# A change to a kernel

A Trainium2 kernel in raw Bass for eight cores. Each change is traced through the code before it is run; then its result is given, and at the end why.

## The inputs

From the reference program:

~~~python
kernel_name = 'mk_sandwich_d1_jaxref_2048_ee11a4'
def setup_inputs(seed: int = 0):
    np.random.seed(seed)
    _w = jnp.asarray
    def _L0_attn_setup():
        import jax, jax.numpy as jnp
        import numpy as np
        B, T, C = (4, 4096, 2048)
        def _scan_op(a, bb):
            g_i, v_i = a
            g_j, v_j = bb
            return (g_j * g_i, g_j * v_i + v_j)
        key = jax.random.key(seed)
        k1, k2 = jax.random.split(key)
        x = jax.random.normal(k1, (B, T, C), dtype=jnp.float32)
        W = jax.random.normal(k2, (2 * C, C), dtype=jnp.float32) * (1.0 / np.sqrt(C))
        b = jnp.zeros((2 * C,), dtype=jnp.float32)
        return {'x': x, 'W': W, 'b': b}
    _L0_attn_in = _L0_attn_setup()
    def _L0_ffn_setup():
        import jax, jax.numpy as jnp
        import numpy as np
        B, S, D, H = (8, 4096, 2048, 5120)
        def ternarize_weight(w):
            abs_mean = jnp.maximum(jnp.mean(jnp.abs(w)), 1e-05)
            thr = 0.7 * abs_mean
            one = jnp.ones((), dtype=w.dtype)
            q = jnp.where(w > thr, one, jnp.where(w < -thr, -one, jnp.zeros((), dtype=w.dtype)))
            return w + jax.lax.stop_gradient(q * abs_mean - w)
        key = jax.random.key(seed)
        k1, k2, k3 = jax.random.split(key, 3)
        x = jax.random.normal(k1, (B, S, D), dtype=jnp.float32)
        w_fc = jax.random.normal(k2, (H, D), dtype=jnp.float32) / np.sqrt(D).astype(np.float32)
        w_proj = jax.random.normal(k3, (D, H), dtype=jnp.float32) / np.sqrt(H).astype(np.float32)
        return {'x': x, 'w_fc': w_fc, 'w_proj': w_proj}
    _L0_ffn_in = _L0_ffn_setup()
    _d = {
        "L0_attn_x": _L0_attn_in["x"],
        "L0_attn_W": _L0_attn_in["W"],
        "L0_attn_b": _L0_attn_in["b"],
        "L0_ffn_w_fc": _L0_ffn_in["w_fc"],
        "L0_ffn_w_proj": _L0_ffn_in["w_proj"],
    }
    _x0 = _d["L0_attn_x"]
    _d["L0_attn_x"] = jax.random.normal(jax.random.fold_in(jax.random.key(seed), 1), (16, 2048, 2048), dtype=_x0.dtype)
    del _x0
    return _d
~~~

## The kernel

This version passes the check below. Parts that the changes do not touch are left out, as marked.

~~~python
import contextlib
import numpy as np
import concourse.bass as bass
import concourse.mybir as mybir
from concourse.bass_utils import run_bass_kernel_spmd
F32 = mybir.dt.float32
BF16 = mybir.dt.bfloat16
FP8 = mybir.dt.float8e4
AF = mybir.ActivationFunctionType
ALU = mybir.AluOpType
AX = mybir.AxisListType
T, C, D, H = 4096, 2048, 4096, 5120
SEQ = 2048
EPS = 1e-5
P = 128
KC = C // P
NP = C // P
CHA = 256
NA = T // CHA
TA = CHA // P
CHF = 512
NF = T // CHF
TF = CHF // P
HT = H // P
NCB = C // 512
HG = 2
NW = 5
NST = 4
NPC = 5
HH = HT // 2
NS = 14
NZ = 7
QDT = FP8
class Line:
    def __init__(self, sem):
        self.sem, self.n, self.todo, self.seen = sem, 0, [], {}
    def wait(self, *marks):
        for m in marks:
            if m is None:
                continue
            if isinstance(m, list):
                self.wait(*m)
                continue
            sem, v = m
            if self.seen.get(sem.name, 0) >= v:
                continue
            self.seen[sem.name] = v
            self.todo.append(lambda e, sem=sem, v=v: e.wait_ge(sem, v))
    def do(self, f, *marks):
        self.wait(*marks)
        self.n += 1
        sem = self.sem
        self.todo.append(lambda e: f(e).then_inc(sem, 1))
        return (sem, self.n)
    def quiet(self, f, *marks):
        self.wait(*marks)
        self.todo.append(f)
    def dma(self, slot, f, *marks):
        self.wait(*marks)
        slot.n += 16
        sem, n = slot.sem, slot.n
        self.todo.append(lambda e: f(e).then_inc(sem, 16))
        return (sem, n)
    def play(self, e):
        for f in self.todo:
            f(e)
class Slot:
    def __init__(self, sem):
        self.sem, self.n = sem, 0
class op:
    @staticmethod
    def activation(*a, **k):
        return lambda e: e.activation(*a, **k)
    @staticmethod
    def bn_aggr(*a, **k):
        return lambda e: e.bn_aggr(*a, **k)
    @staticmethod
    def bn_stats(*a, **k):
        return lambda e: e.bn_stats(*a, **k)
    @staticmethod
    def copy(*a, **k):
        return lambda e: e.copy(*a, **k)
    @staticmethod
    def dma_start(*a, **k):
        return lambda e: e.dma_start(*a, **k)
    @staticmethod
    def matmul(*a, **k):
        return lambda e: e.matmul(*a, **k)
    @staticmethod
    def memset(*a, **k):
        return lambda e: e.memset(*a, **k)
    @staticmethod
    def scalar_tensor_tensor(*a, **k):
        return lambda e: e.scalar_tensor_tensor(*a, **k)
    @staticmethod
    def tensor_copy(*a, **k):
        return lambda e: e.tensor_copy(*a, **k)
    @staticmethod
    def tensor_reduce(*a, **k):
        return lambda e: e.tensor_reduce(*a, **k)
    @staticmethod
    def tensor_scalar(*a, **k):
        return lambda e: e.tensor_scalar(*a, **k)
    @staticmethod
    def tensor_tensor(*a, **k):
        return lambda e: e.tensor_tensor(*a, **k)
    @staticmethod
    def tensor_tensor_scan(*a, **k):
        return lambda e: e.tensor_tensor_scan(*a, **k)
    @staticmethod
    def transpose(*a, **k):
        return lambda e: e.transpose(*a, **k)
def build_program():
    nc = bass.Bass("TRN2", target_bir_lowering=False)
    x_d = nc.dram_tensor("x", [T // P, P, C], F32, kind="ExternalInput").ap()
    w_d = nc.dram_tensor("W", [NP, 2, 2, P, 8 * P], F32, kind="ExternalInput").ap()
    bT_d = nc.dram_tensor("bT", [P, D // P], F32, kind="ExternalInput").ap()
    wfc_d = nc.dram_tensor("wfc", [HT, 2, P, 8 * P], F32, kind="ExternalInput").ap()
    wpj_d = nc.dram_tensor("wpj", [2, HH, 2, P, 2 * 512], F32, kind="ExternalInput").ap()
    id32_d = nc.dram_tensor("id32", [P, P], F32, kind="ExternalInput").ap()
    out_d = nc.dram_tensor("out", [T // P, P, C], F32, kind="ExternalOutput").ap()
    x1_d = nc.dram_tensor("x1_s", [T // P, P, C], F32).ap()
    qfc_d = nc.dram_tensor("qfc_s", [HT, P, KC * P], QDT).ap()
    xh_d = nc.dram_tensor("xh_s", [T // P, P, C], BF16).ap()
    w7_d = nc.dram_tensor("w7_s", [7, P, 2, HH, 512], QDT).ap()
    h_d = nc.dram_tensor("h_s", [T // P, P, HT * P], BF16).ap()
    est = contextlib.ExitStack()
    sem = lambda n: est.enter_context(nc.semaphore(n))
    slots = lambda n, k: [Slot(sem(f"{n}{i}")) for i in range(k)]
    with est:
        PE, DVE, ACT, POOL, SP = (Line(sem("s_" + n)) for n in ("pe", "dve", "act", "pool", "sp"))
        def sb(stack, n, s, d):
            return stack.enter_context(nc.sbuf_tensor(n, s, d))
        bT = sb(est, "bT_sb", [P, D // P], F32)
        id32 = sb(est, "id32_sb", [P, P], F32)
        mhalf = sb(est, "mhalf", [P, 1], F32)
        def columns(name, names, w):
            t = sb(est, name, [P, w * len(names)], F32)
            return {n: t[:, w * i:w * i + w] for i, n in enumerate(names)}
        amc = columns("amc", ("am_fc", "thr_fc", "nthr_fc", "am_pj", "thr_pj", "nthr_pj", "amsq_pj", "red"), 1)
        acc = sb(est, "acc", [P, 80], F32)
        st1 = sb(est, "st1", [P, 24], F32)
        st2 = sb(est, "st2", [P, 24], F32)
        st4 = [st1, st2]
        sm = columns("sm", ("mv1", "mv2", "mv3", "mv4"), 2)
        s1 = columns("s1", ("ve1", "rs1", "nm1", "ve2", "rs2", "ve3", "rs3", "nm3", "ve4", "rs4", "sc4", "bs4"), 1)
        nm2 = sb(est, "nm2", [P, T // P], F32)
        cm = contextlib.ExitStack()
        xin = sb(cm, "xin", [P, C], F32)
        xn = sb(cm, "xn", [P, C], BF16)
        slab = [sb(cm, f"slab{i}", [P, 1024], F32) for i in range(3)]
        xr = sb(cm, "xr", [P, C], F32)
        qst = [sb(cm, f"qst{i}", [P, 1024], QDT) for i in range(3)]
        xn3 = sb(cm, "xn3", [P, C], BF16)
        cm.close()
        cp = contextlib.ExitStack()
        xb = [sb(cp, f"xb{i}", [P, C // 2], F32) for i in range(2)]
        y = [sb(cp, f"y{i}", [P, C], F32) for i in range(2)]
        hs1 = sb(cp, "hs1", [P, HH, P], BF16)
        pc_b = [sb(cp, f"pc{i}", [P, HH, P], BF16) for i in range(3, NPC)]
        cp.close()
        cw = contextlib.ExitStack()
        sb(cw, "gap0", [P, 12 * 1024], FP8)
        xr2 = sb(cw, "xr2", [P, C], F32)
        sb(cw, "gap1", [P, 12 * 1024], FP8)
        NX = 4
        hTx = sb(cw, "hTx", [P, NX, CHA], F32)
        cw.close()
        cf = contextlib.ExitStack()
        wx1 = sb(cf, "wx1", [P, 4, 3, 1024], QDT)
        sb(cf, "gap2", [P, 12 * 1024], FP8)
        hst_b = [sb(cf, f"hst_b{i}", [P, TF, HG, P], BF16) for i in range(NST)]
        wx2 = sb(cf, "wx2", [P, 1, 3, 1024], QDT)
        cf.close()
        sb(est, "below", [P, 39 * 1024], FP8)
        psA = [est.enter_context(nc.psum_tensor(f"psA{i}", [P, 512], F32)) for i in range(4)]
        psB = est.enter_context(nc.psum_tensor("psB", [P, 2048], F32))
        bankA = [t[:, :] for t in psA]
        bankB = [psB[:, i * 512:(i + 1) * 512] for i in range(4)]
        ra = contextlib.ExitStack()
        wt = sb(ra, "wt", [P, NP, 2, KC * P], BF16)
        xnT = [sb(ra, f"xnT{i}", [P, KC, CHA], BF16) for i in range(2)]
        gt = [sb(ra, f"gt{i}", [P, CHA], F32) for i in range(2)]
        NHT = 21
        hTr = sb(ra, "hTr", [P, NHT, CHA], F32)
        ra.close()
        rf = contextlib.ExitStack()
        xn1T0 = sb(rf, "xn1T0", [P, KC, CHF], BF16)
        zb = [sb(rf, f"zb{i}", [P, CHF], F32) for i in range(NZ)]
        wq = sb(rf, "wq", [P, HT, KC * P], QDT)
        xn1T1 = sb(rf, "xn1T1", [P, KC, CHF], BF16)
        q4 = [sb(rf, f"q4_{i}", [P, 4, 512], QDT) for i in range(2)]
        q5 = [sb(rf, f"q5_{i}", [P, 5, 512], QDT) for i in range(2)]
        tx = sb(rf, "tx", [P, KC // 2, CHF // 2], BF16)
        wx0 = sb(rf, "wx0", [P, 9, 3, 1024], QDT)
        rf.close()
        xn1T = [xn1T0, xn1T1]
        wx = [t[:, g] for t, n in ((wx0, 9), (wx1, 4), (wx2, 1)) for g in range(n)]
        rh = contextlib.ExitStack()
        sb(rh, "gap3", [P, 126 * 1024], FP8)
        hst_a = [sb(rh, f"hst_a{i}", [P, TF, HG, P], BF16) for i in range(NST)]
        rh.close()
        rp = contextlib.ExitStack()
        pc = [sb(rp, f"pc{i}", [P, HH, P], BF16) for i in range(3)] + pc_b
        hs0 = sb(rp, "hs0", [P, HH, P], BF16)
        w7 = {}
        w7_half = lambda m, c: w7.__setitem__((m, c), sb(rp, f"w7_{m}{c}", [P, HH, 512], QDT))
        w7_half(6, 1)
        for m in (3, 4, 1, 2):
            w7_half(m, 0)
            w7_half(m, 1)
        w7_half(6, 0)
        sb(rp, "gap4", [P, 6 * 1024], FP8)
        for m in (5, 7):
            w7_half(m, 0)
            w7_half(m, 1)
        rp.close()
        hsum = [hs0, hs1]
        d_c = slots("d_c", 1)[0]
        d_xh = slots("d_xh", 1)[0]
        d_w = slots("d_slab", NW)
        d_xin = slots("d_xin", 1)[0]
        d_tr = slots("d_tr", 2)
        d_xr = slots("d_xr", 2)
        d_xb = slots("d_xb", 2)
        d_st = slots("d_st", 2)
        d_q7 = slots("d_q7", 2)
        d_q = slots("d_q", 3)
        d_wq = slots("d_wq", 10)
        d_wp = slots("d_wp", 7)
        d_hs = slots("d_hs", NST)
        d_pc = slots("d_pc", NPC)
        SP.dma(d_c, op.dma_start(out=bT[:, :], in_=bT_d[:, :]))
        t_const = SP.dma(d_c, op.dma_start(out=id32[:, :], in_=id32_d[:, :]))
        t_half = DVE.do(op.memset(mhalf[:, :], -0.5))
        ring = {"at": 0, "of": 4}
        bank_free = {("A", i): None for i in range(4)} | {("B", i): None for i in range(4)}
        wt_read = {}
        x1_mark = {}
        def next_bank():
            n = ring["at"] % ring["of"]
            ring["at"] += 1
            return ("AB"[n // 4], n % 4), (bankA + bankB)[n]
        xnT_mark = {k: [] for k in range(NA)}
        xnT_free = [None, None]
        xn1T_mark = {q: [] for q in range(NF)}
        xn1T_free = [None, None]
        free = {"xin": None, "xn": None, "nm1": None, "rs1": None, "rs2": None,
                "xn3": None, "nm3": None, "rs3": None, "xr": None, "rs4": None, "sc4": None, "bs4": None}
        def ln_stats(src, t_in):
            for j in range(4):
                t = DVE.do(op.bn_stats(st1[:, 6 * j:6 * j + 6], src[:, 512 * j:512 * j + 512]), t_in)
            t = DVE.do(op.bn_aggr(sm["mv1"][:, :], st1[:, :]), t, free["nm1"])
            t = DVE.do(op.tensor_scalar(out=s1["ve1"][:, :], in0=sm["mv1"][:, 1:2], scalar1=EPS,
                                        scalar2=None, op0=ALU.add), t)
            return POOL.do(op.tensor_tensor(out=s1["rs1"][:, :], in0=s1["ve1"][:, :], in1=mhalf[:, :],
                                            op=ALU.pow), t, t_half, free["rs1"])
        def ln_norm(src, t_rs):
            t = DVE.do(op.scalar_tensor_tensor(
                out=s1["nm1"][:, :], in0=sm["mv1"][:, 0:1], scalar=-1.0, in1=s1["rs1"][:, :],
                op0=ALU.mult, op1=ALU.mult), t_rs, free["rs1"])
            t = ACT.do(op.activation(out=xn[:, :], in_=src[:, :], func=AF.Identity,
                                     bias=s1["nm1"][:, :], scale=s1["rs1"][:, :]), t, free["xn"])
            free["nm1"] = free["rs1"] = t
            return t
        def ln_transpose(n, t):
            k, tt = divmod(n, TA)
            t = SP.dma(d_tr[k % 2], op.dma_start(out=xnT[k % 2][:, :, tt * P:(tt + 1) * P], in_=xn[:, :],
                                                 transpose=True), t, xnT_free[k % 2])
            free["xn"] = t
            xnT_mark[k].append(t)
        def ln_load(n):
            return SP.dma(d_xin, op.dma_start(out=xin[:, :], in_=x_d[n]), free["xin"])
        def rows():
            t_in = ln_load(TA)
            yield
            for n in range(TA, T // P):
                t = ln_stats(xin, t_in)
                yield
                t = ln_norm(xin, t)
                free["xin"] = t
                yield
                if n + 1 < T // P:
                    t_in = ln_load(n + 1)
                yield
                ln_transpose(n, t)
                yield
        xh_mark = {}
        def x3_load(q, tiles=range(TF)):
            for tt in tiles:
                n = q * TF + tt
                xn1T_mark[q].append(SP.dma(d_tr[q % 2], op.dma_start(
                    out=xn1T[q % 2][:, :, tt * P:(tt + 1) * P], in_=xh_d[n], transpose=True),
                    xh_mark[n], xn1T_free[q % 2]))
        qfc_mark = {}
        stage = [s[:, :] for s in slab] + [xr[:, 0:1024], xr[:, 1024:2048]]
        slab_free = [None] * NW
        q_free = [None] * 3
        nslab = [0]
        def slab_load(src, n=3):
            i = nslab[0] % n
            nslab[0] += 1
            t = SP.dma(d_w[i], op.dma_start(out=stage[i], in_=src), slab_free[i])
            return i, t
        acc_free, acc_end = [None], [None]
        phase = [""]
        half = [False]
        def abs_pass(srcs):
            phase[0] = "abs"
            ahead = []
            for n in range(len(srcs)):
                while len(ahead) < min(3, len(srcs) - n):
                    ahead.append(slab_load(srcs[n + len(ahead)]))
                i, t = ahead.pop(0)
                acc_end[0] = slab_free[i] = ACT.do(op.activation(out=stage[i], in_=stage[i], func=AF.Abs,
                                                    accum_out=acc[:, n:n + 1]), t, acc_free[0])
                yield
        def tern_pass(srcs, thr, nthr, dst, marks, share):
            phase[0] = "tern"
            ahead = []
            def lower(n, i, t):
                k = n % 3
                if share:
                    t = ACT.do(op.activation(out=qst[k][:, :], in_=stage[i], func=AF.Sign, scale=1.0 - 2.0 ** -24,
                                             bias=thr, saturate=False), t, q_free[k])
                return t
            def store(n, t):
                q_free[n % 3] = marks[n] = SP.dma(d_q[n % 3], op.dma_start(out=dst(n), in_=qst[n % 3][:, :]), t)
            low = done = None
            for n in range(len(srcs)):
                if done is not None:
                    store(n - 1, done)
                while len(ahead) < min(3, len(srcs) - n):
                    ahead.append(slab_load(srcs[n + len(ahead)]))
                i, t = ahead.pop(0)
                k = n % 3
                if share and low is not None:
                    t = DVE.do(op.scalar_tensor_tensor(
                        out=qst[k][:, :], in0=stage[i], scalar=thr, in1=qst[k][:, :],
                        op0=ALU.is_gt, op1=ALU.min, saturate=False), low)
                else:
                    t = DVE.do(op.tensor_scalar(
                        out=qst[k][:, :], in0=stage[i], scalar1=nthr, scalar2=-1.0,
                        op0=ALU.is_lt, op1=ALU.mult, saturate=False), t, q_free[k])
                    t = DVE.do(op.scalar_tensor_tensor(
                        out=qst[k][:, :], in0=stage[i], scalar=thr, in1=qst[k][:, :],
                        op0=ALU.is_gt, op1=ALU.add, saturate=False), t)
                slab_free[i] = done = t
                half[0] = True
                yield
                half[0] = False
                if ahead:
# ... lines 353 to 355 left out
        def mean_abs(n, am, thr, nthr):
# ... lines 357 to 359 left out
            ones = stage[0][:, 0:P]
            t = DVE.do(op.memset(ones, 1.0), slab_free[0])
            yield
            yield
            yield
            key, bank = next_bank()
            slab_free[0] = t = PE.do(op.matmul(bank[:, 0:1], ones, amc["red"][:, :], start=True, stop=True),
                                     t, bank_free[key])
            yield
# ... lines 369 to 377 left out
        def prep_fc():
            fcs = [wfc_d[ht, k] for ht in range(HT) for k in range(2)]
            yield from abs_pass(fcs)
            yield from mean_abs(80, "am_fc", "thr_fc", "nthr_fc")
            yield from tern_pass(fcs, amc["thr_fc"][:, :], amc["nthr_fc"][:, :],
                                 lambda n: qfc_d[n // 2][:, (n % 2) * 1024:(n % 2 + 1) * 1024], qfc_mark, True)
        q7_free = [[], []]
        q7_done = []
        def prep_pj(start):
# ... lines 387 to 395 left out
            def q4_half(n):
                return q4[(n // 2) % 2][:, 2 * (n % 2):2 * (n % 2) + 2, :].rearrange("p a n -> p (a n)")
            def lower(n, i, t):
                return ACT.do(op.activation(out=q4_half(n), in_=stage[i], func=AF.Sign, scale=1.0 - 2.0 ** -24,
                                            bias=amc["thr_pj"][:, :], saturate=False), t, *q7_free[(n // 2) % 2])
            def store(u, t):
                k, c, g = u % 2, u // HH, u % HH
                SP.dma(d_q7[k], op.dma_start(out=w7_d[0:2, :, c, g, :].rearrange("a p n -> p a n"),
                                             in_=q4[k][:, 0::3, :]), t)
                q7_free[k] = [SP.dma(d_q7[k], op.dma_start(
                    out=w7_d[2:7, :, c, g, :].rearrange("a p n -> p a n"), in_=q5[k][:, :, :]), t)]
            done = low = None
            for n in range(len(pjs)):
                if done is not None:
                    store(n // 2 - 1, done)
                    done = None
# ... lines 412 to 415 left out
                dst = q4_half(n)
                if low is None:
                    low = lower(n, i, t)
                t = DVE.do(op.scalar_tensor_tensor(
                    out=dst, in0=stage[i], scalar=amc["thr_pj"][:, :], in1=dst,
                    op0=ALU.is_gt, op1=ALU.min, saturate=False), low)
                slab_free[i] = t
                half[0] = True
                yield
                half[0] = False
# ... lines 426 to 439 left out
        w_ahead = []
        def w_prefetch(n, depth):
            while len(w_ahead) < min(depth, len(w_todo) - n):
                a = w_todo[n + len(w_ahead)]
                w_ahead.append(slab_load(w_d[a[0], a[1], a[2]], NW))
        def w_load():
            for n, (j, r, k) in enumerate(w_todo):
                w_prefetch(n, NW)
                i, t = w_ahead.pop(0)
                dst = wt[:, j, r, k * 1024:(k + 1) * 1024]
                if r == 0:
                    t = DVE.do(op.tensor_copy(out=dst, in_=stage[i]), t)
                else:
                    t = ACT.do(op.copy(out=dst, in_=stage[i]), t)
                slab_free[i] = t
                w_mark[j, r, k] = t
                if k == 1:
                    yield
        hT_mark = {}
        hT_free = [None] * (NHT + NX)
        gt_free = [None, None]
        gt_at, ngt = {}, [0]
        def hid(k, j):
            n = k * NP + j
            return NHT + n if n < NX else (n - NX) % NHT
        def hT(k, j, a, b):
            i = hid(k, j)
            return hTr[:, i, a:b] if i < NHT else hTx[:, i - NHT, a:b]
        def gemm1(k, j):
            key, bank = next_bank()
            PE.wait(bank_free[key], *xnT_mark[k])
            for role in range(2):
                if k == 0:
                    PE.wait(w_mark[j, role, 0], w_mark[j, role, 1])
                for ct in range(KC):
                    f = op.matmul(
                        bank[:, role * CHA:(role + 1) * CHA], wt[:, j, role, ct * P:(ct + 1) * P],
                        xnT[k % 2][:, ct, :], start=(ct == 0), stop=(ct == KC - 1))
                    if role == 1 and ct == KC - 1:
                        t = PE.do(f)
                    else:
                        PE.quiet(f)
            wt_read[j] = t
            if j == NP - 1:
                xnT_free[k % 2] = t
            return key, bank, t
        def scan(k, j, key, bank, t):
            n, i = ngt[0] % 2, hid(k, j)
            ngt[0] += 1
            if k % (SEQ // CHA) == 0:
                init, t0 = 0.0, None
            else:
                init, t0 = hT(k - 1, j, CHA - 1, CHA), hT_mark[k - 1, j]
            ACT.do(op.activation(out=gt[n][:, :], in_=bank[:, 0:CHA], func=AF.Sigmoid,
                                 bias=bT[:, j:j + 1]), t, t_const, gt_free[n])
            t = ACT.do(op.activation(out=hT(k, j, 0, CHA), in_=bank[:, CHA:2 * CHA], func=AF.Tanh,
                                     bias=bT[:, NP + j:NP + j + 1]), hT_free[i])
            bank_free[key] = t
            t = DVE.do(op.tensor_tensor_scan(
# ... lines 499 to 502 left out
        t_trans = {}
        def trans(k, tt, pairs):
            for j in pairs:
                i = hid(k, j)
                PE.wait(hT_mark[k, j], *(bank_free["B", b] for b in range(4)), t_const)
                t = PE.do(op.transpose(
                    psB[:, j * P:(j + 1) * P], hT(k, j, tt * P, (tt + 1) * P), id32[:, :]))
                t_trans[k, tt] = t
                if tt == TA - 1:
                    hT_free[i] = t
        class Back:
            def __init__(self, k):
                self.k, self.t, self.buf, self.t_x = k, {}, {}, {}
            def x(self, tt):
                row = self.k * TA + tt
                other = self.k == 0 and tt == 1
                self.buf[tt] = xr2 if other else xr
                before = slab_free[0:2] if other else [free["xr"], slab_free[3], slab_free[4]]
                self.t_x[tt] = POOL.dma(d_xr[other], op.dma_start(out=self.buf[tt][:, :], in_=x_d[row]), *before)
            def s(self, tt):
                for j in range(4):
                    tb = DVE.do(op.bn_stats(st2[:, 6 * j:6 * j + 6], psB[:, 512 * j:512 * j + 512]),
                                t_trans[self.k, tt])
                t = DVE.do(op.bn_aggr(sm["mv2"][:, :], st2[:, :]), tb)
                t = DVE.do(op.tensor_scalar(out=s1["ve2"][:, :], in0=sm["mv2"][:, 1:2], scalar1=EPS,
                                            scalar2=None, op0=ALU.add), t)
                self.t[tt] = POOL.do(op.tensor_tensor(out=s1["rs2"][:, :], in0=s1["ve2"][:, :], in1=mhalf[:, :],
                                                      op=ALU.pow), t, t_half, free["rs2"])
            def t_(self, tt):
                buf = self.buf[tt]
                row = self.k * TA + tt
                self.tn = DVE.do(op.scalar_tensor_tensor(
                    out=nm2[:, row:row + 1], in0=sm["mv2"][:, 0:1], scalar=-1.0, in1=s1["rs2"][:, :],
                    op0=ALU.mult, op1=ALU.mult), self.t[tt])
                t = DVE.do(op.scalar_tensor_tensor(
                    out=buf[:, :], in0=psB[:, :], scalar=s1["rs2"][:, :], in1=buf[:, :],
                    op0=ALU.mult, op1=ALU.add), self.t_x[tt])
                for b in range(4):
                    bank_free["B", b] = t
                free["rs2"] = self.t[tt] = t
                x1_mark[row] = POOL.dma(d_st[buf is xr2], op.dma_start(out=x1_d[row], in_=buf[:, :]), t)
            def s3(self, tt):
                for j in range(4):
                    t = DVE.do(op.bn_stats(st2[:, 6 * j:6 * j + 6], self.buf[tt][:, 512 * j:512 * j + 512]), self.t[tt])
                t = DVE.do(op.bn_aggr(sm["mv3"][:, :], st2[:, :]), t, free["nm3"])
                t = DVE.do(op.tensor_scalar(out=s1["ve3"][:, :], in0=sm["mv3"][:, 1:2], scalar1=EPS,
                                            scalar2=None, op0=ALU.add), t)
                self.t[tt] = POOL.do(op.tensor_tensor(out=s1["rs3"][:, :], in0=s1["ve3"][:, :], in1=mhalf[:, :],
                                                      op=ALU.pow), t, t_half, free["rs3"])
            def n3(self, tt):
                row, buf = self.k * TA + tt, self.buf[tt]
                t = DVE.do(op.scalar_tensor_tensor(
                    out=s1["nm3"][:, :], in0=sm["mv3"][:, 0:1], scalar=-1.0, in1=s1["rs3"][:, :],
                    op0=ALU.mult, op1=ALU.mult), self.t[tt], free["rs3"])
                t = ACT.do(op.activation(out=xn3[:, :], in_=buf[:, :], func=AF.Identity,
                                         bias=s1["nm3"][:, :], scale=s1["rs3"][:, :]), t, free["xn3"])
                free["nm3"] = free["rs3"] = t
                free["xn3"] = xh_mark[row] = POOL.dma(d_xh, op.dma_start(out=xh_d[row], in_=xn3[:, :]), t)
                if buf is xr2:
                    slab_free[0] = slab_free[1] = [x1_mark[row], t]
                else:
                    free["xr"] = [x1_mark[row], t]
        wq_mark = {}
        hst_free = [[] for _ in range(NST)]
# ... lines 567 to 571 left out
        def wq_load(g):
            wq_mark[g] = SP.dma(
                d_wq[g], op.dma_start(out=wq[:, 4 * g:4 * g + 4, :], in_=qfc_d[4 * g:4 * g + 4].rearrange("a p c -> p a c")),
                wt_read[4 + g], *(qfc_mark[8 * g + m] for m in range(8)))
        def z_next():
            i = nz[0] % NZ
            nz[0] += 1
            return i
        def hst_next():
            i = nhst[0] % NST
            nhst[0] += 1
            return i
        def hst_of(q, i):
            return (hst_b if q else hst_a)[i]
        def h_store(q, i, ht, t):
            m = POOL.dma(d_hs[i], op.dma_start(
                out=h_d[q * TF:(q + 1) * TF, :, ht * P:(ht + HG) * P].rearrange("a p c -> p a c"),
                in_=hst_of(q, i)[:, :, :, :].rearrange("p a s b -> p a (s b)")), t)
            hst_free[i] = [m]
            h_mark[q].append(m)
        at = {}
        def fc(q, ht):
            key, bank = next_bank()
            PE.wait(bank_free[key], wq_mark[ht // 4], *xn1T_mark[q])
            for ct in range(KC):
                f = op.matmul(bank, wq[:, ht, ct * P:(ct + 1) * P], xn1T[q % 2][:, ct, :],
                              start=(ct == 0), stop=(ct == KC - 1))
                if ct == KC - 1:
                    t = PE.do(f)
                else:
                    PE.quiet(f)
            fc_read[ht] = t
            z = z_next()
            t = ACT.do(op.activation(out=zb[z][:, :], in_=bank, func=AF.Relu, scale=amc["am_fc"][:, :]),
                       t, z_free[z])
            bank_free[key] = t
# ... lines 608 to 610 left out
            t = ACT.do(op.activation(out=hst_of(q, i)[:, :, ht % HG, :],
                                     in_=zb[z][:, :].rearrange("p (a b) -> p a b", a=TF),
                                     func=AF.Square), t, *hst_free[i])
            z_free[z] = t
            if ht % HG == HG - 1:
                h_store(q, i, ht - 1, t)
        K2, T2 = KC // 2, CHF // 2
        def wq_of(g, r, c):
            return wq[:, g + HH * (r - 1), (c - 1) * K2 * P:c * K2 * P]
        def wx_make(g, *marks):
            DVE.wait(wq_mark[g // 4], wq_mark[(g + HH) // 4], *marks)
            for n, (a, b) in enumerate((((1, 1), (2, 2)), ((1, 1), (1, 2)), ((2, 1), (2, 2)))):
                t = DVE.do(op.tensor_tensor(out=wx[g][:, n, :], in0=wq_of(g, *a), in1=wq_of(g, *b), op=ALU.add,
                                            saturate=False))
            wx_mark[g] = t
        def wx_place(g):
            DVE.do(op.tensor_tensor(out=wq_of(g, 1, 2), in0=wq_of(g, 1, 2), in1=wq_of(g, 2, 2), op=ALU.subtract,
                                    saturate=False), wx_mark[g], fc_read[g + HH])
            wx_mark[g] = DVE.do(op.tensor_tensor(out=wq_of(g, 2, 1), in0=wq_of(g, 1, 1), in1=wq_of(g, 2, 1),
                                                 op=ALU.subtract, saturate=False))
        def w_operand(g, m, ct):
            c = slice(ct * P, (ct + 1) * P)
            if m in (1, 5, 2):
                return wx[g][:, {1: 0, 5: 1, 2: 2}[m], c]
            return wq_of(g, *{3: (1, 1), 4: (2, 2), 7: (1, 2), 6: (2, 1)}[m])[:, c]
        def b_of(x, r, c):
            return x[:, (r - 1) * K2:r * K2, (c - 1) * T2:c * T2]
        t_mark = {}
        def t_make(q):
            x, o = xn1T[q % 2], xn1T[(q + 1) % 2]
            at["t"] = {3: b_of(o, 1, 1), 1: b_of(o, 1, 2), 7: b_of(o, 2, 1), 4: b_of(o, 2, 2), 6: tx[:, :, :],
                       5: b_of(x, 2, 2), 2: b_of(x, 1, 1)}
            DVE.wait(fc_read[HT - 1], st_end[0], *xn1T_mark[q])
            for m, a, b, o in ((3, (1, 2), (2, 2), ALU.subtract), (1, (1, 1), (2, 2), ALU.add),
                               (7, (2, 1), (2, 2), ALU.add), (4, (2, 1), (1, 1), ALU.subtract),
                               (6, (1, 1), (1, 2), ALU.add)):
                t_mark[q, m] = DVE.do(op.tensor_tensor(out=at["t"][m], in0=b_of(x, *a), in1=b_of(x, *b), op=o))
        def seven(q, g):
# ... lines 649 to 651 left out
            def put(r, c, bank, t):
                zi[r, c] = z = z_next()
                zm[r, c] = ACT.do(op.copy(out=zb[z][:, :], in_=bank), t, z_free[z])
                return zm[r, c]
            def add(r, c, bank, t, how="add"):
                z = zb[zi[r, c]][:, :]
                a, b, o = {"add": (z, bank, ALU.add), "sub": (z, bank, ALU.subtract), "rsub": (bank, z, ALU.subtract)}[how]
                zm[r, c] = DVE.do(op.tensor_tensor(out=z, in0=a, in1=b, op=o), t, zm[r, c])
                return zm[r, c]
            def finish(r, c):
                z, i = zi[r, c], hs[r]
                t = ACT.do(op.activation(out=zb[z][:, :], in_=zb[z][:, :], func=AF.Relu, scale=amc["am_fc"][:, :]),
                           zm[r, c])
                t = ACT.do(op.activation(
                    out=hst_of(q, i)[:, 2 * c - 2:2 * c, :, :].rearrange("p a s b -> p s a b"),
                    in_=zb[z][:, :].rearrange("p (s a b) -> p s a b", s=2, a=2), func=AF.Square), t, *hst_free[i])
                z_free[z] = t
                h_part[r] += 1
                if h_part[r] == 2:
                    h_store(q, i, g + HH * (r - 1), t)
            for m in (5, 2, 3, 1, 7, 4, 6):
                key, bank = next_bank()
                PE.wait(bank_free[key], t_mark.get((q, m)), wx_mark[g], wx_mark[g + 1])
                for s in range(2):
                    for ct in range(K2):
                        f = op.matmul(bank[:, s * T2:(s + 1) * T2], w_operand(g + s, m, ct), at["t"][m][:, ct, :],
                                      start=(ct == 0), stop=(ct == K2 - 1))
                        if s == 1 and ct == K2 - 1:
                            t = PE.do(f)
                        else:
                            PE.quiet(f)
                if m == 5:
# ... lines 684 to 707 left out
        NPR = T // P // 2
# ... lines 709 to 716 left out
        def w7_load(m, *marks):
            for c in range(2):
                w7_mark[m] = SP.dma(d_wp[m - 1], op.dma_start(out=w7[m, c][:, :, :], in_=w7_d[W7_AT[m]][:, c]),
                                    *marks, *q7_done)
        def a_load(p, r, c):
            i, marks = pc_free.pop(0)
            t = 2 * p + r - 1
            a_at[p, r, c] = i
            a_mark[p, r, c] = SP.dma(d_pc[i], op.dma_start(
                out=pc[i][:, :, :], in_=h_d[t][:, (c - 1) * HH * P:c * HH * P].rearrange("p (a b) -> p a b", a=HH)),
                *marks, *h_mark[t // TF])
        def a_of(p, rc):
            return pc[a_at[p, rc // 10, rc % 10]]
        def a_sum(p, m, a, b, o):
            i = nsum[0] % 2
            nsum[0] += 1
            t = DVE.do(op.tensor_tensor(out=hsum[i][:, :, :], in0=a_of(p, a)[:, :, :], in1=a_of(p, b)[:, :, :], op=o),
                       a_mark[p, a // 10, a % 10], a_mark[p, b // 10, b % 10], *s_free[i])
            s_mark[p, m] = (i, t)
            return t
        def product(p, m, use):
            raw = {3: 11, 4: 22}.get(m)
            if raw:
                lhs = a_of(p, raw)
                PE.wait(a_mark[p, raw // 10, raw % 10])
            else:
                i, t = s_mark[p, m]
                lhs = hsum[i]
                PE.wait(t)
            PE.wait(w7_mark[m])
            for c in range(2):
                key, bank = next_bank()
                PE.wait(bank_free[key])
                for ht in range(HH):
                    f = op.matmul(bank, lhs[:, ht, :], w7[m, c][:, ht, :], start=(ht == 0), stop=(ht == HH - 1))
                    if ht == HH - 1:
                        t = PE.do(f)
                    else:
                        PE.quiet(f)
                bank_free[key] = use(c, bank, t)
# ... lines 757 to 760 left out
        def y_at(r, h, c):
            return y[r - 1][:, ((h - 1) * 2 + c) * 512:((h - 1) * 2 + c + 1) * 512]
        def y_set(r, h, c, bank, t):
            y_mark[r, h, c] = ACT.do(op.copy(out=y_at(r, h, c), in_=bank), t, *y_free[r - 1])
            return y_mark[r, h, c]
        def y_add(r, h, c, bank, t, how="add", last=False):
            a, b, o = {"add": (bank, y_at(r, h, c), ALU.add), "sub": (y_at(r, h, c), bank, ALU.subtract),
                       "rsub": (bank, y_at(r, h, c), ALU.subtract)}[how]
            m = DVE.do(op.tensor_tensor(out=y_at(r, h, c), in0=a, in1=b, op=o), t, y_mark[r, h, c])
            y_mark[r, h, c] = m
            if last:
                n = (h - 1) * 2 + c
                y_mark[r, h, c] = DVE.do(op.bn_stats(st4[r - 1][:, 6 * n:6 * n + 6], y_at(r, h, c)), m, st4_free[r - 1])
            return m
        def use3(c, bank, t):
            y_set(1, 2, c, bank, t)
            return y_set(2, 2, c, bank, t)
        def use1(c, bank, t):
            m = y_set(1, 1, c, bank, t)
            DVE.wait(m)
            return y_add(2, 2, c, bank, t)
        def use5(c, bank, t):
            y_add(1, 2, c, bank, t, last=True)
            return y_add(1, 1, c, bank, t, "sub")
        def use7(c, bank, t):
            return y_add(1, 1, c, bank, t)
        def use4(c, bank, t):
            m = y_set(2, 1, c, bank, t)
            DVE.wait(m)
            return y_add(1, 1, c, bank, t, "sub", last=True)
        def use2(c, bank, t):
            y_add(2, 1, c, bank, t, "rsub", last=True)
            return y_add(2, 2, c, bank, t, "sub")
        def use6(c, bank, t):
            return y_add(2, 2, c, bank, t, last=True)
        def xb_load(t):
            for i in range(2):
                k = nxb[0] % 2
                nxb[0] += 1
                xb_mark[t, i] = SP.dma(d_xb[k], op.dma_start(out=xb[k][:, :], in_=x1_d[t][:, i * 1024:(i + 1) * 1024]),
                                       xb_free[k], x1_mark[t])
        def ln4(t, r, pieces):
            m = DVE.do(op.bn_aggr(sm["mv4"][:, :], st4[r - 1][:, :]), *(y_mark[r, h, c] for h in (1, 2) for c in (0, 1)),
                       free["bs4"])
            st4_free[r - 1] = m
            m = DVE.do(op.tensor_scalar(out=s1["ve4"][:, :], in0=sm["mv4"][:, 1:2],
                                        scalar1=amc["amsq_pj"][:, :], scalar2=EPS,
                                        op0=ALU.mult, op1=ALU.add), m)
            m = POOL.do(op.tensor_tensor(out=s1["rs4"][:, :], in0=s1["ve4"][:, :], in1=mhalf[:, :],
                                         op=ALU.pow), m, t_half, free["rs4"])
            m = DVE.do(op.tensor_scalar(out=s1["sc4"][:, :], in0=s1["rs4"][:, :],
                                        scalar1=amc["am_pj"][:, :], scalar2=None, op0=ALU.mult), m, free["sc4"])
            free["rs4"] = m
            mb = DVE.do(op.scalar_tensor_tensor(
                out=s1["bs4"][:, :], in0=sm["mv4"][:, 0:1], scalar=-1.0, in1=s1["sc4"][:, :],
                op0=ALU.mult, op1=ALU.mult), m, free["bs4"])
            mb = DVE.do(op.tensor_tensor(out=s1["bs4"][:, :], in0=s1["bs4"][:, :], in1=nm2[:, t:t + 1], op=ALU.add), mb)
            w = 1024 // pieces
            for i in range(2):
                x = xb[i]
                for j in range(pieces):
                    c = slice(j * w, (j + 1) * w)
                    cy = slice(i * 1024 + j * w, i * 1024 + (j + 1) * w)
                    m = ACT.do(op.activation(out=x[:, c], in_=x[:, c], func=AF.Identity,
                                             bias=s1["bs4"][:, :]), mb, xb_mark[t, i])
                    free["bs4"] = m
                    m = DVE.do(op.scalar_tensor_tensor(
                        out=x[:, c], in0=y[r - 1][:, cy], scalar=s1["sc4"][:, :], in1=x[:, c],
                        op0=ALU.mult, op1=ALU.add), m)
                    free["sc4"] = m
                    xb_free[i] = POOL.dma(d_st[i], op.dma_start(out=out_d[t][:, cy], in_=x[:, c]), m)
            y_free[r - 1] = [m]
        def pair(p):
            nxt = p + 1 < NPR
            m3 = product(p, 3, use3)
            if nxt:
                a_load(p + 1, 1, 1)
            a_sum(p, 5, 11, 12, ALU.add)
            product(p, 1, use1)
            xb_load(2 * p)
            t = a_sum(p, 7, 12, 22, ALU.subtract)
            pc_free.append((a_at[p, 1, 2], [t]))
            product(p, 5, use5)
            if nxt:
                a_load(p + 1, 2, 2)
            t2 = a_sum(p, 2, 21, 22, ALU.add)
            product(p, 7, use7)
            t = a_sum(p, 6, 21, 11, ALU.subtract)
            pc_free.append((a_at[p, 1, 1], [t, m3]))
            pc_free.append((a_at[p, 2, 1], [t]))
            m4 = product(p, 4, use4)
            pc_free.append((a_at[p, 2, 2], [m4, t2]))
            ln4(2 * p, 1, 1)
            if nxt:
                a_load(p + 1, 1, 2)
                a_load(p + 1, 2, 1)
            product(p, 2, use2)
            xb_load(2 * p + 1)
            if nxt:
                a_sum(p + 1, 1, 11, 22, ALU.add)
            product(p, 6, use6)
            ln4(2 * p + 1, 2, 1 if nxt else 2)
        def step(g, n=1):
            for _ in range(n):
                if g is None or next(g, "end") == "end":
                    return
        def drain(g):
            for _ in g:
                pass
        PREP = prep_fc()
        owed = [0.0]
        def prep_steps(g, rate):
            owed[0] += rate
            while owed[0] >= 1.0:
                owed[0] -= 1.0
                step(g)
        t_a = SP.dma(d_xin, op.dma_start(out=xin[:, :], in_=x_d[0]))
        t_b = SP.dma(d_xb[0], op.dma_start(out=xr[:, :], in_=x_d[1]))
        w_prefetch(0, 3)
        wl = w_load()
        free["xin"] = t_a = ln_norm(xin, ln_stats(xin, t_a))
        ln_transpose(0, t_a)
        slab_free[3] = slab_free[4] = t_b = ln_norm(xr, ln_stats(xr, t_b))
        step(wl, 1)
        ln_transpose(1, t_b)
        step(wl, 1)
        ROWS = rows()
        step(ROWS)
        BACK = {0: "x0", 2: "s0", 3: "t0", 4: "q0", 6: "n0", 7: "x1 s1", 10: "t1", 11: "q1", 13: "n1"}
        def back_do(back, parts):
            for p in parts.split():
                part = {"x": back.x, "s": back.s, "t": back.t_, "q": back.s3, "n": back.n3}[p[0]]
                part(int(p[1]))
        def back_slot(back, j):
            if j < 2:
                trans(back.k, 0, [13 + j])
            back_do(back, BACK.get(j, ""))
        def back_late(back, j):
            if j == 1:
                trans(back.k, 0, [15])
            if j == 5:
                trans(back.k, 1, range(NP))
        AHEAD = 9
        for j in range(NP):
            step(ROWS, {0: 2, 1: 2, 2: 2, 3: 2, 12: 1, 13: 1, 14: 1}.get(j, 0))
            step(wl, 2)
            if j >= 13:
                trans(0, 0, range(11) if j == 13 else [j - 3])
            scan(0, j, *gemm1(0, j))
            if j >= NP - AHEAD:
                scan(1, j - (NP - AHEAD), *gemm1(1, j - (NP - AHEAD)))
        back = Back(0)
        late = []
        for j in range(AHEAD, NP):
            n = j - AHEAD
            step(ROWS, {0: 2, 2: 2, 3: 1}.get(n, 0))
            if n == 0:
                trans(0, 0, [13, 14, 15])
            back_do(back, {0: "x0 x1", 1: "s0", 2: "t0", 3: "q0", 4: "s1 n0", 5: "t1", 6: "q1"}.get(n, ""))
            late.append((j, gemm1(1, j)))
            if n == 2:
                trans(0, 1, range(NP))
                free["xn3"] = t_trans[0, 1]
            if n >= 2:
                for m, g in late:
                    scan(1, m, *g)
                late = []
        q_free = [t_trans[0, 1]] * 3
        for k in range(2, NA):
            last = k == NA - 1
            for j in range(NP):
                if k == 2 and j == 0:
                    first, back = back, Back(1)
                    back_do(first, "n1")
                    trans(1, 0, range(13))
                back_slot(back, j)
                if j >= 13:
                    trans(k, 0, range(11) if j == 13 else [j - 3])
                if last:
                    if j == 4:
                        xn1T_free[0] = wt_read[1]
                        x3_load(0)
                elif j in (0, 2, 3, 4, 8, 10, 11, 12):
                    step(ROWS)
                twice = phase[0] == "tern" and j in (5, 9)
                if phase[0] != "tern":
                    step(PREP, (k, j) > (2, 0))
                elif j in (1, 5, 6, 9, 12, 13, 14, 15):
                    step(PREP)
                if last and j in (11, 13):
                    wq_load((j - 11) // 2)
                g = gemm1(k, j)
                back_late(back, j)
                scan(k, j, *g)
                if half[0]:
                    step(PREP)
                if twice:
                    step(PREP, 2)
            back = Back(k)
        drain(PREP)
        xn1T_free[1] = wt_read[NP - 1]
        PREP2 = prep_pj(wt_read[NP - 1])
        def prep_two(rate):
            prep_steps(PREP2, rate)
            if half[0]:
                step(PREP2)
        for ht in range(HT):
            if ht < NP:
# ... lines 969 to 982 left out
        q7_free[0] = q7_free[1] = [m for f in hst_free for m in f]
        hst_free = [[free["xr"]] + f for f in hst_free]
        ring["of"], ring["at"] = 8, 0
        plain = list(range(NS, HH)) + list(range(HH + NS, HT))
        FIRST = 2
        for q in range(1, NF):
# ... lines 989 to 997 left out
            for g in range(0, NS, 2):
                for n, _ in enumerate(seven(q, g)):
                    if not last and n < 6:
                        prep_two(0.34 if phase[0] == "abs" else 0.28)
            xn1T_free[(q + 1) % 2] = st_end[0]
            if last:
# ... lines 1004 to 1010 left out
            for n, ht in enumerate(plain[FIRST:]):
                if not last:
                    if n == 0:
                        x3_load(q + 1)
                    if n < 8:
                        prep_two(1.6 if phase[0] == "abs" else 0.97)
                elif n == 6:
                    w7_load(4, fc_read[HH - 1])
# ... lines 1019 to 1027 left out
        xb_free = [st_end[0], st_end[0]]
        y_free = [[st_end[0], *slab_free[:3]], [st_end[0], *slab_free[:3]]]
        a_sum(0, 1, 11, 22, ALU.add)
        for p in range(NPR):
            pair(p)
        for s in d_st:
            SP.wait((s.sem, s.n))
            POOL.wait((s.sem, s.n))
        with nc.Block() as block:
            @block.sync
            def _(e):
                SP.play(e)
            @block.tensor
            def _(e):
                PE.play(e)
            @block.vector
            def _(e):
                DVE.play(e)
            @block.scalar
            def _(e):
                ACT.play(e)
            @block.gpsimd
            def _(e):
                POOL.play(e)
    return nc
def kernel(L0_attn_x, L0_attn_W, L0_attn_b, L0_ffn_w_fc, L0_ffn_w_proj):
# ... lines 1054 to 1063 left out
    for i in range(8):
        xs = c(x[2 * i:2 * i + 2]).reshape(T // P, P, C)
        in_maps.append(dict(x=xs, W=Wl, bT=bT, wfc=wfcl, wpj=wpjl, id32=id32))
    res = run_bass_kernel_spmd(nc, in_maps, core_ids=list(range(8)))
    outs = [np.asarray(r["out"]).reshape(2, SEQ, C) for r in res.results]
    return np.concatenate(outs, axis=0)
~~~

## The check

Each version is built for the chip and then run in the instruction-level simulator with its race detector on. The run must end, and the outputs must be finite and agree with the reference within bounds. A version can fail by a data race, a semaphore race, a deadlock, NaN or inf, wrong values, a read of memory that it has not written, or a refusal by the build. The simulator fills memory that was never written with NaN and refuses most reads of bytes that still belong to an earlier tile.

## Change 1, to the kernel above

~~~diff
--- before.py
+++ after.py
@@ -184,6 +184,10 @@
         NHT = 21
         hTr = sb(ra, "hTr", [P, NHT, CHA], F32)
         ra.close()
+        rs = contextlib.ExitStack()
+        sb(rs, "gap5", [P, 146 * 1024], FP8)
+        xs = sb(rs, "xs", [P, C], F32)
+        rs.close()
         rf = contextlib.ExitStack()
         xn1T0 = sb(rf, "xn1T0", [P, KC, CHF], BF16)
         zb = [sb(rf, f"zb{i}", [P, CHF], F32) for i in range(NZ)]
@@ -255,20 +259,23 @@
                                         scalar2=None, op0=ALU.add), t)
             return POOL.do(op.tensor_tensor(out=s1["rs1"][:, :], in0=s1["ve1"][:, :], in1=mhalf[:, :],
                                             op=ALU.pow), t, t_half, free["rs1"])
-        def ln_norm(src, t_rs):
+        def ln_norm(src, t_rs, out=None):
             t = DVE.do(op.scalar_tensor_tensor(
                 out=s1["nm1"][:, :], in0=sm["mv1"][:, 0:1], scalar=-1.0, in1=s1["rs1"][:, :],
                 op0=ALU.mult, op1=ALU.mult), t_rs, free["rs1"])
-            t = ACT.do(op.activation(out=xn[:, :], in_=src[:, :], func=AF.Identity,
-                                     bias=s1["nm1"][:, :], scale=s1["rs1"][:, :]), t, free["xn"])
+            t = ACT.do(op.activation(out=(xn if out is None else out)[:, :], in_=src[:, :], func=AF.Identity,
+                                     bias=s1["nm1"][:, :], scale=s1["rs1"][:, :]), t, free["xn"] if out is None else None)
             free["nm1"] = free["rs1"] = t
             return t
-        def ln_transpose(n, t):
+        def ln_transpose(n, t, src=None):
             k, tt = divmod(n, TA)
-            t = SP.dma(d_tr[k % 2], op.dma_start(out=xnT[k % 2][:, :, tt * P:(tt + 1) * P], in_=xn[:, :],
-                                                 transpose=True), t, xnT_free[k % 2])
-            free["xn"] = t
+            t = SP.dma(d_tr[k % 2], op.dma_start(out=xnT[k % 2][:, :, tt * P:(tt + 1) * P],
+                                                 in_=(xn if src is None else src)[:, :], transpose=True),
+                       t, xnT_free[k % 2])
+            if src is None:
+                free["xn"] = t
             xnT_mark[k].append(t)
+            return t
         def ln_load(n):
             return SP.dma(d_xin, op.dma_start(out=xin[:, :], in_=x_d[n]), free["xin"])
         def rows():
@@ -875,15 +882,18 @@
                 owed[0] -= 1.0
                 step(g)
         t_a = SP.dma(d_xin, op.dma_start(out=xin[:, :], in_=x_d[0]))
-        t_b = SP.dma(d_xb[0], op.dma_start(out=xr[:, :], in_=x_d[1]))
-        w_prefetch(0, 3)
+        t_b = SP.dma(d_xb[0], op.dma_start(out=xs[:, :], in_=x_d[1]))
+        w_prefetch(0, NW)
         wl = w_load()
-        free["xin"] = t_a = ln_norm(xin, ln_stats(xin, t_a))
+        t_a = ln_stats(xin, t_a)
+        step(wl, 2)
+        free["xin"] = t_a = ln_norm(xin, t_a)
+        t_b = ln_stats(xs, t_b)
         ln_transpose(0, t_a)
-        slab_free[3] = slab_free[4] = t_b = ln_norm(xr, ln_stats(xr, t_b))
+        t_b = ln_norm(xs, t_b, xn3)
+        hT_free[0:8] = [t_b] * 8
         step(wl, 1)
-        ln_transpose(1, t_b)
-        step(wl, 1)
+        hT_free[NHT + 3] = ln_transpose(1, t_b, xn3)
         ROWS = rows()
         step(ROWS)
         BACK = {0: "x0", 2: "s0", 3: "t0", 4: "q0", 6: "n0", 7: "x1 s1", 10: "t1", 11: "q1", 13: "n1"}
~~~

### Trace

1. The hunks in order.
- Hunk 1 adds stack `rs`: `gap5` (146 KiB) and `xs` [P, C] F32 (8 KiB), aliasing the `ra` region.
- Hunk 2 gives `ln_norm` an `out` and `ln_transpose` a `src`. With them set, `free["xn"]` is neither waited on nor updated, and the DMA mark is returned.
- Hunk 3 loads row 1 into `xs` instead of `xr`, prefetches 5 slabs, and reorders the statistics calls. It normalises row 1 into `xn3`, drops `slab_free[3] = slab_free[4] = ...`, and sets `hT_free[0:8]` and `hT_free[NHT + 3]`.

2. Addresses. Let B be the offset after `nm2`; each closed stack is taken to restart at its opening offset.
- In `cm`: `xin` 0-8 KiB, `xn` 8-12, slabs 12-24, `xr` 24-32, `qst` 32-35, `xn3` 35-39. The total matches `below` at 39 KiB.
- In `cw`: `gap0` 0-12, `xr2` 12-20, `gap1` 20-32, `hTx` 32-36. So `hTx[:, 3]` is 35-36 KiB and overlaps the first KiB of `xn3`.
- In `ra`, from B+39: `wt` 16·2·2048·2 B = 128 KiB, `xnT` 2×8 KiB to 144, `gt` to 146, `hTr` 146-167.
- `xs` is 146-154 KiB, exactly `hTr[:, 0:8]`. The peak of 154 KiB is below 167, so space does not grow.

3. Is `xs` safe against `hTr`? `xs` is written by the load `t_b`, read by the four `bn_stats`, then by the ACT in `ln_norm(xs, t_b, xn3)`. That ACT waits on the DVE `nm1`, which waits on the POOL pow, which follows the stats chain. `hid(0, j)` for j=4..11 is 0..7. The Tanh in `scan` waits `hT_free[i]`, now that ACT's mark. Slots 8 and up lie outside `xs`. The line `hT_free[0:8] = [t_b] * 8` closes this, and the slice keeps the list length at 25.

4. `xn3` against `hTx[:, 3]`. `hid(0, 3)` = NHT+3 = 24. Its Tanh waits `hT_free[24]`, the row-1 transpose mark (`d_tr0`, 32). `d_tr0` carries row 0 (16) and row 1 (32). Row 4 is the next user and waits `xnT_free[0]`, so 32 means both landed. Every wait uses 32 or includes it, apart from `free["xn"]`, taken in step 7. The later `n3` write to `xn3` waits `t_trans[0, 1]`, which follows `gemm1(0, ·)` on PE and hence both transposes. The source `xn3` is bf16 in SBUF and the DMA is issued from SP, which suits a transpose.

5. Slabs 3 and 4 are `xr[:, 0:1024]` and `xr[:, 1024:2048]`. The removed assignment guarded them against row 1 sitting in `xr`. Row 1 now sits in `xs`, so `w_prefetch(0, NW)` writes them first, with `slab_free` at None. `w_todo` is left out; with `k` innermost, `step(wl, 2)` consumes n=0..3. At n=1 the prefetch reloads slab 0 after `slab_free[0]`, the copy of n=0. Each `d_slab` semaphore has one load in flight at a time, since a reload waits for the copy that waited for the previous load. The weight ring holds.

6. The statistics scalars. DVE order is now: stats 0, aggr 0, `ve1`, two or so weight copies, `nm1`(0), stats 1, aggr 1, `ve1`, `nm1`(1).
- `bn_stats` of row 1 overwrites `st1`. The `ve1` op waited on aggr 0, so the read had completed.
- `bn_aggr` of row 1 overwrites `mv1` and waits `free["nm1"]`. `ln_norm(xin, t_a)` precedes `ln_stats(xs, t_b)`, so this is ACT norm 0, which waited on `nm1`(0).
- POOL's `rs1` write waits `free["rs1"]`, the same mark.
- `ve1` is rewritten after `nm1`(0) waited on the first pow.
No scalar is overwritten early.

7. `free["xn"]` stays at the row-0 transpose, (`d_tr0`, 16). Before the change the row-1 transpose could not issue until row 0 had landed: its producer, ACT norm 1, waited `free["xn"]` = (`d_tr0`, 16). That was the only waiter on 16. Now norm 1 passes `None`, and the wait on 16 moves to row 2's norm in `rows()`: `t, free["xn"] if out is None else None`. Is the row-1 transpose still ordered after row 0's completion?
- SP stream: load 0, load 1, five slabs, four more slabs (n=1,2,3 prefetch slabs 5, 6, 7; three loads, correcting the count), then transpose 0 after norm 0.
- `step(wl, 1)` then issues loads for n=4 and n=5, waiting `slab_free[3]` and `slab_free[4]`, which are copies.
- Transpose 1 waits norm 1 and `xnT_free[0]` = None.
None of these waits depends on `d_tr0`. Norm 1 depends on the stats, pow and `nm1`, not on transpose 0. Both DMAs can therefore be in flight on `d_tr0` together.

8. The wait itself. In the first loop, j=0 runs `step(ROWS, 2)`: `ln_stats(xin, t_in)`, then `ln_norm(xin, t)` for row 2. ACT emits `wait_ge(d_tr0, 16)`, and `seen` does not skip it, because ACT has not yet waited on `d_tr0`. The wait on 32 comes later, in `scan(0, 3)`. The Trainium skill's "DMA: Bandwidth & Descriptors" states that with two DMAs in flight on one semaphore, a wait for 16 can pass on the later DMA's increments before the earlier has landed, and that completion is not FIFO per issuing engine. So 16 can be met by increments of either transpose. Unless another path orders it, ACT then overwrites `xn` while transpose 0 may still read it.

9. Does another path order row 2's norm after both transposes? Its other wait is `nm1`(2), which follows stats 2 and the row-2 load `ln_load(TA)`. That load is issued by SP after transpose 1 but waits only `free["xin"]` (norm 0). Issue order on SP alone gives no completion order. The weight copies ahead on ACT and DVE wait on `d_slab` marks only. But stats 2 wait for that load's full count, and the load is queued behind both transposes and spreads over all 16 engines, so by the same page both have finished reading before row 2's norm. In the later rows the old order survives: row 3's norm waits (`d_tr1`, 16) before row 3's transpose can issue.

10. Remaining places. PE waits `*xnT_mark[0]`, 16 then 32, and `Line.wait` emits both. Its wait on 16 is now ambiguous, though the following wait on 32 makes it harmless for data. No cycle appears: SP's slab waits are on copies that precede them, and DVE's `nm1`(0) waits on a pow that needs only earlier DVE work. `gt` ends at 146 KiB and does not touch `xs`.

11. Weighing. Layout, aliasing, slab ring and scalar reuse all close. The open fault is on `d_tr0`: the increments of transpose 1 are unordered with PE's wait for 16, on every schedule, since the link through norm 1 was removed. The first thing met is a wait that different increments can satisfy. If the detector does not credit step 9's path, the write to `xn` against transpose 0's read may be reported as a data race instead. A semaphore race is expected.

Verdict before the run: it fails with a semaphore race (chance of passing: 10 in 100).

### Result

The version failed with a semaphore race.

~~~text
SemaphoreRace: PE (I-1542) waits for semaphore $113 d_tr0 >= 16, which can be met by SP (I-62) (incremented it to 16) and also by SP (I-67) (incremented it to 32): on hardware the wait may pass after either.
~~~

## Trying a fix

Steps 7, 8 and 10 found it: PE's wait for d_tr0 >= 16 can be met by SP (I-62), row 0's transpose, or SP (I-67), row 1's. A repair must issue row 1's only after mark 16.

~~~diff
--- before.py
+++ after.py
@@ -894,5 +894,5 @@
         hT_free[0:8] = [t_b] * 8
         step(wl, 1)
-        hT_free[NHT + 3] = ln_transpose(1, t_b, xn3)
+        hT_free[NHT + 3] = ln_transpose(1, [t_b, free["xn"]], xn3)
         ROWS = rows()
         step(ROWS)
~~~

SP now waits for `free["xn"]`, the mark 16 on `d_tr0`, before it issues row 1's transpose. Its increments then follow those that every wait for 16 counted, on PE and on ACT. Transpose 0 needs nothing issued after that wait, so no cycle appears, and space is unchanged. Row 4's increments stay behind `gemm1(0, 15)`. The remaining risk is a hidden fault in the new aliases or in left-out lines; the printed guards appear complete. Chance of passing: 90 in 100.

The patched version passed the check.

The run confirms that the wait on `free["xn"]` closes the race, and it shows no second fault; the patched version was not run on a chip. This is a cure: PE and ACT wait for a count that transpose 0 alone can supply. The "must" of the try is too strong: a semaphore of its own for row 1's transpose would remove the ambiguity as well. The overlap of the two transposes is given up, and SP issues nothing behind transpose 1, row 2's load included, until transpose 0 has landed. Norm 1 may still run earlier, into `xn3`.

## Why change 1 failed

An increment that a wait did not count is safe when it is ordered after the wait, or after the increments that the wait counted. The Trainium skill's "DMA: Bandwidth & Descriptors" gives the reason: of two DMAs in flight on one semaphore, the later one's increments can fill the earlier one's count. Before the change, norm 1's wait on `free["xn"]`, needed for the buffer `xn`, also gave that order.

PE's wait alone would do no harm on a chip, since its wait for 32 follows. ACT's wait in row 2's norm is on the same mark, and there the full count of row 2's load, which `nm1`(2) follows, shows that transpose 0 has finished reading `xn`.

The trace in hindsight. Step 7 decided it: the wait on `free["xn"]` was the link between the two transposes, and it was removed. The message names PE's wait, which step 10 found. Step 7's "That was the only waiter on 16" is false: PE also waited on 16 through `*xnT_mark[k]` in the original, so there were two waiters. The slab counts in steps 5 and 7 rested on the left-out `w_todo`. The result settles the doubt of step 11: the semaphore race is reported, and not a race on `xn`. The patched version keeps the aliasing, slab ring and scalar order of steps 2 to 6, and passes.

To carry over. When a change gives the second of two DMAs on one semaphore its own source buffer, check whether the dropped buffer wait was what kept it from issuing before the first landed. If so, and nothing else orders the second DMA after the first has landed or after the wait, a wait for the first DMA's count can be met by either.
